# A change to a kernel

A Trainium2 kernel in raw Bass. Each change is traced through the code before it is run; then its result is given, and at the end why.

## The inputs

From the reference program:

~~~python
kernel_name = 'mk_adj_resnorm_d1_adj_r2_406f9f'
_drawn_inputs = setup_inputs
def setup_inputs(seed: int=0):
    np.random.seed(seed)
    _w = jnp.asarray
    def _rec_inputs():
        import jax
        import jax.numpy as jnp
        _gk = jax.random.key(seed)
        x = -0.0001538 + 1 * jax.random.normal(jax.random.fold_in(_gk, 1), (32, 256, 384), jnp.float32)
        _a = jax.random.bernoulli(jax.random.fold_in(_gk, 2), 0.0078125, (32, 256, 256))
        _af = _a.astype(jnp.float32)
        _af = _af * jax.random.uniform(jax.random.fold_in(_gk, 3), (32, 256, 256), jnp.float32, 0.05, 0.999992)
        adj = _af
        return (x, adj)
    x, adj = _rec_inputs()
    def _L0_gnn_setup():
        import jax, jax.numpy as jnp
        import numpy as np
        B, N, D, H = (8, 512, 384, 12)
        HD = D // H
        def _split_heads(x):
            b, n, _ = x.shape
            return x.reshape(b, n, H, HD).transpose(0, 2, 1, 3)
        key = jax.random.key(seed)
        ks = jax.random.split(key, 10)
        input_graph = jax.random.normal(ks[0], (B, N, D), dtype=jnp.float32)
        u = jax.random.uniform(ks[1], (B, N, N), dtype=jnp.float32)
        keep = jax.random.uniform(ks[2], (B, N, N)) < 0.15
        adj = jnp.where(keep, u, 0.0)
        s = 1.0 / np.sqrt(D)
        Wq = jax.random.normal(ks[3], (D, D), dtype=jnp.float32) * s
        bq = jnp.zeros((D,), dtype=jnp.float32)
        Wk = jax.random.normal(ks[4], (D, D), dtype=jnp.float32) * s
        bk = jnp.zeros((D,), dtype=jnp.float32)
        Wv = jax.random.normal(ks[5], (D, D), dtype=jnp.float32) * s
        bv = jnp.zeros((D,), dtype=jnp.float32)
        beta = jnp.asarray(0.1, dtype=jnp.float32)
        return {'input_graph': input_graph, 'adj': adj, 'Wq': Wq, 'bq': bq, 'Wk': Wk, 'bk': bk, 'Wv': Wv, 'bv': bv, 'beta': beta}
    _L0_gnn_all = _L0_gnn_setup()
    _L0_gnn_in = {k: v for k, v in _L0_gnn_all.items() if k in ('Wq', 'bq', 'Wk', 'bk', 'Wv', 'bv', 'beta')}
    del _L0_gnn_all
    return {'x': x, 'adj': adj, 'L0_gnn_Wq': _L0_gnn_in['Wq'], 'L0_gnn_bq': _L0_gnn_in['bq'], 'L0_gnn_Wk': _L0_gnn_in['Wk'], 'L0_gnn_bk': _L0_gnn_in['bk'], 'L0_gnn_Wv': _L0_gnn_in['Wv'], 'L0_gnn_bv': _L0_gnn_in['bv'], 'L0_gnn_beta': _L0_gnn_in['beta']}
def setup_inputs(seed=0):
    import zlib
    import numpy as np
    out = dict(_drawn_inputs(seed))
    spreads = {'L0_gnn_bq': (0.0, 0.322), 'L0_gnn_bk': (0.0, 0.8), 'L0_gnn_bv': (0.0, 0.1)}
    factors = {}
    for name, (base, spread) in spreads.items():
        noise = np.random.default_rng([zlib.crc32(name.encode()), seed]).standard_normal(out[name].shape)
        drawn = base * np.exp(spread * noise) if base else spread * noise
        out[name] = jnp.asarray(drawn.astype(out[name].dtype))
    for name, factor in factors.items():
        out[name] = (out[name] * factor).astype(out[name].dtype)
    return out
~~~

## The kernel

This version passes the check below. Lines that stand in the diff are not repeated here, as marked.

~~~python
from contextlib import ExitStack
import concourse.bass as bass
from concourse import mybir
F32 = mybir.dt.float32
F32R = mybir.dt.float32r
I32 = mybir.dt.int32
ALU = mybir.AluOpType
ACT = mybir.ActivationFunctionType
P = 128
MASKED = -9.0e15
BIG = 3.0e38
EPS = 1e-5
RSQRT_SEED = 0x5F3759DF
NEWTON = 3
DMA = 16
def graph_attention_program(nc, x, adj, wq, bq, wk, bk, wv, bv, beta, out):
    B, N, D = x.shape
    HD = 32
    H = D // HD
    T = N // P
    C = D // P
# ... lines 22 to 56 stand in the diff
        act_taken.append(act_taken[-1] + (kind in ACT_JOBS))
        dve_taken.append(dve_taken[-1] + (kind in DVE_JOBS))
    x_v = x.rearrange("b (t p) d -> b p t d", p=P)
    adj_v = adj.rearrange("b (t p) k -> b p t k", p=P)
    out_v = out.rearrange("b (t p) d -> b p t d", p=P)
    ctx = ExitStack()
    with ctx:
        def sb(name, shape, dt=F32):
# ... lines 65 to 93 stand in the diff
        stats = sb("stats", [P, T, 6])
        mean_var = sb("mean_var", [P, T, 2])
        var_eps = sb("var_eps", [P, T])
        half_bits = sb("half_bits", [P, T], I32)
        rstd = sb("rstd", [P, T])
        nt_a = sb("nt_a", [P, T])
# ... lines 100 to 106 stand in the diff
        last_var, last_rstd, last_a, last_b, last_c, last_shift = (
            sb(f"last_{name}", [P, T]) for name in ("var", "rstd", "a", "b", "c", "shift"))
        o_sb = sb("o_sb", [P, 2, T, D])
        def bank(name):
            return ctx.enter_context(nc.psum_tensor(name, [P, 512], F32))
        s_bank = [bank(f"s_bank{j}") for j in range(J)]
        t_bank = [bank(f"t_bank{n}") for n in range(NT)]
        j_bank = [bank(f"j_bank{n}") for n in range(NJ)]
# ... lines 115 to 121 stand in the diff
        ident_ready = sem("ident_ready")
        bias_scaled = sem("bias_scaled")
        w_high_ready = sem("w_high_ready")
        w_low_ready = sem("w_low_ready")
        job_ready = sem("job_ready")
        taken_a = sem("taken_a")
        taken_v = sem("taken_v")
        scores_ready = sem("scores_ready")
        max_ready = sem("max_ready")
        exp_ready = sem("exp_ready")
# ... lines 132 to 137 stand in the diff
        bias_ready = sem("bias_ready")
        res_ready = sem("res_ready")
        y_ready = sem("y_ready")
        stats_ready = sem("stats_ready")
        moments_ready = sem("moments_ready")
        var_ready = sem("var_ready")
        half_ready = sem("half_ready")
        chain = sem("chain")
        normed = sem("normed")
        last_chain = sem("last_chain")
        last_normed = sem("last_normed")
        passed_v, passed_p = sem("passed_v"), sem("passed_p")
        def wait(eng, s, value):
            if value > 0:
                eng.wait_ge(s, value)
        def wait_taken(eng, r):
            wait(eng, taken_a, act_taken[r + 1])
# ... lines 155 to 175 stand in the diff
            load_adj(0)
# ... lines 177 to 192 stand in the diff
            sp.wait_ge(out_done[0], DMA * (B // 2))
            sp.wait_ge(out_done[1], DMA * (B // 2 - 1 + T))
        @block.tensor
        def _(pe):
            def project(kind, a, n, b):
                if a == 0 and kind in "QKV" and n == 0:
                    pe.wait_ge(w_high_ready, 1 + "QKV".index(kind))
                wait(pe, taken_v, dve_taken[place["X", C - 1, n] + 1])
                q = "QKV".index(kind)
                m = 0
                for wp, xp in ((w_high, xt_high), (w_high, xt_low), (w_low, xt_high)):
                    if wp is w_low and n == 0:
                        pe.wait_ge(w_low_ready, 1 + q)
                    for c in range(C):
                        if kind == "V":
                            mm = pe.matmul(b[:, 0:D], xp[:, n % 2, c, a * P:(a + 1) * P], wp[:, q, c, :],
                                           start=(m == 0), stop=(m == 3 * C - 1))
                        else:
                            mm = pe.matmul(b[:, 0:N], wp[:, q, c, a * P:(a + 1) * P], xp[:, n % 2, c, :],
                                           start=(m == 0), stop=(m == 3 * C - 1))
                        m += 1
# ... lines 214 to 237 stand in the diff
                r = place[job]
                b = j_bank[r % NJ]
                if r >= NJ:
                    wait_taken(pe, r - NJ)
                if kind == "X":
                    mm = turn_x(a, n, b)
                elif kind == "O":
                    mm = values(a, n, b)
                elif kind == "G":
                    mm = turn_heads(a, n, b)
                else:
                    mm = project(kind, a, n, b)
                mm.then_inc(job_ready, 1)
            def scores(n, g):
                wait_taken(pe, place["K", g, n])
                wait(pe, max_ready, T * (H * n + J * g))
                for t in range(T):
                    for j in range(J):
                        rows = slice(HD * j, HD * (j + 1))
                        mm = pe.matmul(s_bank[j][:, t * N:(t + 1) * N], qk[rows, n % 2, 0, g, t * P:(t + 1) * P],
                                       qk[rows, n % 2, 1, g, :], start=True, stop=True)
# ... lines 259 to 268 stand in the diff
                                          probs[:, (T * s + t) % (T * NX), k * P:(k + 1) * P], ident[:, :])
                mm.then_inc(turned, 1)
            pe.wait_ge(ident_ready, 1)
            for job in first_jobs:
                run(job)
            scores(0, 0)
            for job in second_jobs:
# ... lines 276 to 282 stand in the diff
                        if h < H - J:
                            scores(n, h // J + 1)
                        elif n + 1 < B:
                            scores(n + 1, 0)
            for job in last_jobs:
                run(job)
        @block.scalar
# ... lines 290 to 296 stand in the diff
                                         ACT.Exp, bias=neg_max[:, n % 2, t, h:h + 1], scale=-1.0,
                                         accum_out=row_sum[:, n % 2, t, h:h + 1]).then_inc(exp_ready, 1)
            def take(job):
                kind, a, n = job
                if kind not in ACT_JOBS:
                    return
                b = j_bank[place[job] % NJ]
                wait_job(act, job)
# ... lines 305 to 321 stand in the diff
                nc.scalar.activation(w_high[:, n, :, :], w_raw[:, n, :, :], ACT.Identity,
                                     scale=scale if n == 0 else 1.0).then_inc(w_high_ready, 1)
            with nc.allow_non_contiguous_dma("a few small biases"):
                for n, b in enumerate((bq, bk)):
                    act.dma_start(qk_bias[:, n, :], b.rearrange("(g p) -> p g", p=P)).then_inc(qk_bias_in, DMA)
                act.dma_start(beta_col[:, :], beta.to_broadcast([P, 1])).then_inc(small_in, DMA)
                act.dma_start(bv_row[:, :], bv.rearrange("(a d) -> a d", a=1).to_broadcast([P, D])).then_inc(small_in, DMA)
            for job in first_jobs[:C]:
                take(job)
            weights_high(0)
            act.wait_ge(bias_scaled, 1)
            take(first_jobs[C])
            weights_high(1)
            for job in first_jobs[C + 1:]:
                take(job)
            weights_high(2)
            for h in range(2):
                exps(h)
            for job in second_jobs:
                take(job)
            for n in range(B):
                for h in range(H):
# ... lines 344 to 354 stand in the diff
                dve.sem_inc(passed_v, 1)
            def maxima(s):
                n, h = s // H, s % H
                dve.wait_ge(scores_ready, s + 1)
                if h == 0:
                    dve.wait_ge(bias_ready, n + 1)
                for t in range(T):
                    wait(dve, exp_ready, T * (s - NH) + t + 1)
                    take_wait()
                    nc.vector.tensor_tensor_reduce(
                        neg_scores[:, (T * s + t) % (T * NH), :], s_bank[h % J][:, t * N:(t + 1) * N],
                        bias_sb[:, n % 2, t, :], -1.0, BIG, ALU.add, ALU.min,
                        neg_max[:, n % 2, t, h:h + 1]).then_inc(max_ready, 1)
            def take(job):
                kind, a, n = job
                if kind not in DVE_JOBS:
                    return
                b = j_bank[place[job] % NJ]
                if kind == "K":
                    wait_job(dve, job)
                    ins = nc.vector.tensor_scalar(qk[:, n % 2, 1, a, :], b[:, 0:N], qk_bias[:, 1, a:a + 1], None, ALU.add)
                elif kind == "X":
                    dve.wait_ge(taken_a, act_taken[place[job] + 1])
                    ins = nc.vector.tensor_tensor(xt_low[:, n % 2, a, :], b[:, 0:N], xt_high[:, n % 2, a, :].bitcast(F32),
                                                  ALU.subtract)
# ... lines 380 to 406 stand in the diff
                    dve.wait_ge(y_ready, n + 1)
                nc.vector.bn_stats(stats[:, t, :], y_sb[:, t, :]).then_inc(stats_ready, 1)
            def gather_moments(n):
                wait(dve, normed, T * n)
                for t in range(T):
                    dve.wait_ge(stats_ready, T * n + t + 1)
                    take_wait()
                    nc.vector.bn_aggr(mean_var[:, t, :], stats[:, t, :]).then_inc(moments_ready, 1)
            def seed(n):
                dve.wait_ge(var_ready, n + 1)
                nc.vector.tensor_scalar(half_bits[:, :], var_eps[:, :].bitcast(I32), 1, None,
                                        ALU.logical_shift_right).then_inc(half_ready, 1)
            def norm_last():
                step = [0]
                def link(ins):
                    step[0] += 1
                    ins.then_inc(last_chain, 1)
                    dve.wait_ge(last_chain, step[0])
# ... lines 425 to 431 stand in the diff
                        ins.then_inc(last_chain, 1)
                        step[0] += 1
                link(ins)
                for t in range(T):
                    ins = nc.vector.bn_aggr(last_mean_var[:, t, :], last_stats[:, t, :])
                    if t < T - 1:
                        ins.then_inc(last_chain, 1)
                        step[0] += 1
                link(ins)
                link(nc.vector.tensor_scalar(last_var[:, :], last_mean_var[:, :, 1], 1.0, EPS, ALU.mult, ALU.add))
                link(nc.vector.tensor_scalar(last_half[:, :], last_var[:, :].bitcast(I32), 1, None,
                                             ALU.logical_shift_right))
                link(nc.vector.tensor_scalar(last_rstd[:, :].bitcast(I32), last_half[:, :], -1.0, float(RSQRT_SEED),
                                             ALU.mult, ALU.add))
                for _ in range(NEWTON):
                    link(nc.vector.tensor_tensor(last_a[:, :], last_rstd[:, :], last_rstd[:, :], ALU.mult))
                    link(nc.vector.tensor_tensor(last_b[:, :], last_a[:, :], last_var[:, :], ALU.mult))
                    link(nc.vector.tensor_scalar(last_c[:, :], last_b[:, :], -0.5, 1.5, ALU.mult, ALU.add))
                    link(nc.vector.tensor_tensor(last_rstd[:, :], last_rstd[:, :], last_c[:, :], ALU.mult))
                link(nc.vector.tensor_tensor(last_shift[:, :], last_mean_var[:, :, 0], last_rstd[:, :], ALU.mult))
                dve.wait_ge(out_done[1], DMA * (B // 2 - 1))
                take_wait()
                for t in range(T):
                    nc.vector.tensor_scalar(o_sb[:, 1, t, :], last_y[:, t, :], last_rstd[:, t:t + 1],
                                            last_shift[:, t:t + 1], ALU.mult, ALU.subtract).then_inc(last_normed, 1)
            def weights_low(n):
                dve.wait_ge(w_high_ready, n + 1)
                if n == 0:
                    ins = nc.vector.scalar_tensor_tensor(w_low[:, n, :, :], w_raw[:, n, :, :], scale,
                                                         w_high[:, n, :, :].bitcast(F32), ALU.mult, ALU.subtract)
                else:
                    ins = nc.vector.tensor_tensor(w_low[:, n, :, :], w_raw[:, n, :, :], w_high[:, n, :, :].bitcast(F32),
                                                  ALU.subtract)
                ins.then_inc(w_low_ready, 1)
            for job in first_jobs[:C]:
                take(job)
            dve.wait_ge(qk_bias_in, 2 * DMA)
            nc.vector.tensor_scalar(qk_bias[:, 0, :], qk_bias[:, 0, :], scale, None, ALU.mult).then_inc(bias_scaled, 1)
            weights_low(0)
            edges(0)
            weights_low(1)
            for job in first_jobs[C:]:
                take(job)
            maxima(0)
# ... lines 476 to 484 stand in the diff
                for h in range(H):
# ... lines 486 to 492 stand in the diff
                            if ahead < B * H:
                                maxima(ahead)
                    if h == 0 and n + 1 < B:
                        edges(n + 1)
                    if h % J == 0:
                        if h > 0:
# ... lines 499 to 514 stand in the diff
            def take_wait():
                pool.sem_inc(passed_p, 1)
            nc.gpsimd.memset(ident[:, :], 0.0).then_inc(ident_zero, 1)
            pool.wait_ge(ident_zero, 1)
            nc.gpsimd.affine_select(out=ident[:, :], in_=ident[:, :], compare_op=ALU.not_equal, fill=1.0, base=0,
                                    pattern=[[-1, P]], channel_multiplier=1).then_inc(ident_ready, 1)
            pool.wait_ge(small_in, 2 * DMA)
            def bias(n):
                pool.wait_ge(adj_in[n % 2], (n // 2 + 1) * DMA)
                wait(pool, bias_ready, n)
                take_wait()
                nc.gpsimd.tensor_scalar(adj_beta[:, :, :], adj_sb[:, n % 2, :, :], 0.0, beta_col[:, 0:1],
# ... lines 527 to 545 stand in the diff
                    step[0] += 1
                    ins.then_inc(chain, 1)
                    pool.wait_ge(chain, CHAIN * n + step[0])
                    take_wait()
                pool.wait_ge(moments_ready, T * (n + 1))
                take_wait()
                nc.gpsimd.tensor_scalar(var_eps[:, :], mean_var[:, :, 1], 1.0, EPS, ALU.mult, ALU.add).then_inc(var_ready, 1)
                pool.wait_ge(var_ready, n + 1)
                pool.wait_ge(half_ready, n + 1)
                take_wait()
                link(nc.gpsimd.tensor_scalar(rstd[:, :].bitcast(I32), half_bits[:, :], -1.0, float(RSQRT_SEED),
                                             ALU.mult, ALU.add))
                for _ in range(NEWTON):
                    link(nc.gpsimd.tensor_tensor(nt_a[:, :], rstd[:, :], rstd[:, :], ALU.mult))
                    link(nc.gpsimd.tensor_tensor(nt_b[:, :], nt_a[:, :], var_eps[:, :], ALU.mult))
                    link(nc.gpsimd.tensor_scalar(nt_c[:, :], nt_b[:, :], -0.5, 1.5, ALU.mult, ALU.add))
                    link(nc.gpsimd.tensor_tensor(rstd[:, :], rstd[:, :], nt_c[:, :], ALU.mult))
                link(nc.gpsimd.tensor_tensor(shift[:, :], mean_var[:, :, 0], rstd[:, :], ALU.mult))
                assert step[0] == CHAIN
                wait(pool, out_done[n % 2], (n // 2) * DMA)
                take_wait()
                for t in range(T):
                    nc.gpsimd.tensor_scalar(o_sb[:, n % 2, t, :], y_sb[:, t, :], rstd[:, t:t + 1], shift[:, t:t + 1],
                                            ALU.mult, ALU.subtract).then_inc(normed, 1)
            bias(0)
            residual(0)
# ... lines 572 to 583 stand in the diff
    import concourse.bacc as _bacc
    from concourse import mybir as _mybir
    from concourse.bass_utils import run_bass_kernel_spmd as _run
    nc = _bacc.Bacc("TRN2", target_bir_lowering=False, num_devices=1)
    arrays, args = {}, []
    for name in _INS:
        a = _np.ascontiguousarray(inputs[name])
        if a.ndim == 0 or name.endswith("beta"):
            a = a.reshape(1, 1)
        arrays[f"in_{name}_dram"] = a
        args.append(nc.dram_tensor(f"in_{name}_dram", a.shape, _mybir.dt.from_np(a.dtype), kind="ExternalInput").ap())
    shape = inputs["x"].shape
    args.append(nc.dram_tensor("out_0_dram", shape, _mybir.dt.float32, kind="ExternalOutput").ap())
    graph_attention_program(nc, *args)
    r = _run(nc, [arrays], core_ids=[0])
    return r.results[0]["out_0_dram"]
~~~

## The check

Each version is built for the chip and then run in the instruction-level simulator with its race detector on. The run must end, and the outputs must be finite and agree with the reference within bounds. A version can fail by a data race, a semaphore race, a deadlock, NaN or inf, wrong values, a read of memory that it has not written, or a refusal by the build. The simulator fills memory that was never written with NaN and refuses most reads of bytes that still belong to an earlier tile.

## Change 1, to the kernel above

~~~diff
--- before.py
+++ after.py
@@ -22,35 +22,57 @@
     G = D // P
     J = P // HD
     NH = 4
-    NX = 8
+    NX = 6
+    XB = 5
+    HV = 8
     NT = 2
     NJ = 2
     NP = 8
     CHAIN = 4 * NEWTON + 2
     scale = float(HD) ** -0.5
+    def by_blocks(n, h):
+        return n < B - 1 and h < HV
     def jobs_of(n, h):
-        jobs = {
-            0: (("O", 2, n - 1),),
-            1: (("Q", 0, n + 1),),
-            2: (("G", 2, n - 1), ("K", 0, n + 1)),
-            3: (("V", 0, n + 1),),
-            4: (("O", 0, n),),
-            5: (("X", 0, n + 2), ("Q", 1, n + 1)),
-            6: (("G", 0, n), ("K", 1, n + 1)),
-            7: (("X", 1, n + 2), ("Q", 2, n + 1)),
-            8: (("O", 1, n),),
-            9: (("X", 2, n + 2), ("K", 2, n + 1)),
-            10: (("G", 1, n),),
-            11: (("V", 1, n + 1),),
-        }.get(h, ())
-        return tuple(job for job in jobs if 0 <= job[2] < B)
+        if n < B - 1:
+            jobs = {
+                0: (("O", 1, n - 2),),
+                1: (("Q", 0, n + 1),),
+                2: (("G", 1, n - 2), ("K", 0, n + 1)),
+                3: (("V", 0, n + 1),),
+                4: (("O", 2, n - 1),),
+                5: (("X", 0, n + 2), ("Q", 1, n + 1)),
+                6: (("G", 2, n - 1), ("K", 1, n + 1)),
+                7: (("X", 1, n + 2), ("Q", 2, n + 1)),
+                8: (("O", 0, n - 1),),
+                9: (("X", 2, n + 2), ("K", 2, n + 1)),
+                10: (("G", 0, n - 1),),
+                11: (("V", 1, n + 1),),
+            }
+        else:
+            jobs = {
+                0: (("O", 1, n - 2),),
+                1: (("O", 2, n - 1),),
+                2: (("G", 1, n - 2),),
+                3: (("G", 2, n - 1),),
+                5: (("O", 0, n),),
+                7: (("G", 0, n),),
+                8: (("O", 0, n - 1),),
+                9: (("O", 1, n - 1),),
+                10: (("G", 0, n - 1), ("G", 1, n - 1)),
+                11: (("O", 1, n),),
+            }
+        return tuple(job for job in jobs.get(h, ()) if 0 <= job[2] < B)
     first_jobs = tuple(("X", c, 0) for c in range(C))
     first_jobs += tuple(("Q", g, 0) for g in range(G)) + (("K", 0, 0),)
     second_jobs = tuple(("K", g, 0) for g in range(1, G))
     second_jobs += tuple(("V", t, 0) for t in range(T)) + tuple(("X", c, 1) for c in range(C))
-    last_jobs = (("O", G - 1, B - 1), ("G", G - 1, B - 1))
+    last_jobs = (("G", 1, B - 1), ("O", 2, B - 1), ("G", 2, B - 1))
     ring = [*first_jobs, *second_jobs, *(job for n in range(B) for h in range(H) for job in jobs_of(n, h)), *last_jobs]
     place = {job: r for r, job in enumerate(ring)}
+    turned_before = [0]
+    for step in range(B * H):
+        turned_before.append(turned_before[-1] + (not by_blocks(step // H, step % H)))
+    heads_slot = {job[1:]: i % 2 for i, job in enumerate([job for job in ring if job[0] == "O"])}
     ACT_JOBS, DVE_JOBS = "QVXO", "KXG"
     act_taken, dve_taken = [0], [0]
     for kind, _, _ in ring:
@@ -65,29 +87,30 @@
             return ctx.enter_context(nc.sbuf_tensor(name, shape, dt))
         def sem(name):
             return ctx.enter_context(nc.semaphore(name))
-        w_raw = sb("w_raw", [P, 3, C, D])
+        blocks = sb("blocks", [P, 2, 2 * J, HV, T, HD])
+        w_raw = blocks[:, 1, :, :, :, :].rearrange("p k h t q -> p (k h t q)")[:, 0:3 * C * D].rearrange(
+            "p (n c d) -> p n c d", n=3, c=C)
         w_high = sb("w_high", [P, 3, C, D], F32R)
         w_low = sb("w_low", [P, 3, C, D], F32R)
         qk_bias = sb("qk_bias", [P, 2, G])
         bv_row = sb("bv_row", [P, D])
         beta_col = sb("beta_col", [P, 1])
         ident = sb("ident", [P, P])
-        x_sb = sb("x_sb", [P, 2, T, D])
+        x_sb = sb("x_sb", [P, XB, T, D])
         adj_sb = sb("adj_sb", [P, 2, T, N])
         adj_beta = sb("adj_beta", [P, T, N])
-        not_edge = sb("not_edge", [P, T, N])
         bias_sb = sb("bias_sb", [P, 2, T, N])
-        x_res = sb("x_res", [P, 2, T, D])
         xt_high = sb("xt_high", [P, 2, C, N], F32R)
         xt_low = sb("xt_low", [P, 2, C, N], F32R)
         qk = sb("qk", [P, 2, 2, G, N])
-        v_sb = sb("v_sb", [P, 2, T, D])
+        v_sb = sb("v_sb", [P, 3, T, D])
         neg_scores = sb("neg_scores", [P, T * NH, N])
         neg_max = sb("neg_max", [P, 2, T, H])
         probs = sb("probs", [P, T * NX, N])
         row_sum = sb("row_sum", [P, 2, T, H])
         inv_sum = sb("inv_sum", [P, 2, T, H])
         probs_t = sb("probs_t", [P, NP, T, N])
+        shuffled = sb("shuffled", [P, 2, T, J, HV, T, HD])
         heads_t = sb("heads_t", [P, 2, N])
         att = sb("att", [P, 2, T, D])
         y_sb = sb("y_sb", [P, T, D])
@@ -100,7 +123,6 @@
         nt_b = sb("nt_b", [P, T])
         nt_c = sb("nt_c", [P, T])
         shift = sb("shift", [P, T])
-        last_y = sb("last_y", [P, T, D])
         last_stats = sb("last_stats", [P, T, 6])
         last_mean_var = sb("last_mean_var", [P, T, 2])
         last_half = sb("last_half", [P, T], I32)
@@ -115,7 +137,7 @@
         w_in = [sem(f"w_in{n}") for n in range(3)]
         qk_bias_in = sem("qk_bias_in")
         small_in = sem("small_in")
-        x_in = [sem(f"x_in{n}") for n in range(2)]
+        x_in = [sem(f"x_in{n}") for n in range(XB)]
         adj_in = [sem(f"adj_in{n}") for n in range(2)]
         out_done = [sem(f"out_done{n}") for n in range(2)]
         ident_zero = sem("ident_zero")
@@ -132,6 +154,8 @@
         turned = sem("turned")
         probs_t_v = sem("probs_t_v")
         probs_t_a = sem("probs_t_a")
+        blocks_ready = sem("blocks_ready")
+        shuffled_in = [sem(f"shuffled_in{n}") for n in range(2)]
         inv_ready = sem("inv_ready")
         not_edge_ready = sem("not_edge_ready")
         adj_beta_ready = sem("adj_beta_ready")
@@ -155,21 +179,44 @@
             wait(eng, taken_v, dve_taken[r + 1])
         def wait_job(eng, job):
             eng.wait_ge(job_ready, place[job] + 1)
-        def by_scalar(h):
-            return h % 3 == 1
-        act_copied = [sum(by_scalar(h % H) for h in range(s)) for s in range(B * H + 1)]
-        def wait_copied(eng, s):
-            wait(eng, probs_t_a, act_copied[s])
-            wait(eng, probs_t_v, s - act_copied[s])
+        def by_scalar(i):
+            return i < J * (B - 1) or i % 2 == 1
+        act_copied = [sum(by_scalar(i) for i in range(m)) for m in range(turned_before[-1] + 1)]
+        def wait_copied(eng, m):
+            wait(eng, probs_t_a, act_copied[m])
+            wait(eng, probs_t_v, m - act_copied[m])
+        def reader(i):
+            n, h = (i // J, HV + i % J) if i < J * (B - 1) else (B - 1, i - J * (B - 1))
+            return "O", h // J, n
+        def wait_probs_free(eng, s):
+            if s >= NX:
+                before = s - NX
+                if by_blocks(before // H, before % H):
+                    wait(eng, blocks_ready, before + 1 - turned_before[before])
+                else:
+                    wait(eng, turned, turned_before[before + 1])
         block = ctx.enter_context(nc.Block())
         @block.sync
         def _(sp):
             def load_w(n):
                 sp.dma_start(w_raw[:, n, :, :], (wq, wk, wv)[n].rearrange("(c p) n -> p c n", p=P)).then_inc(w_in[n], DMA)
             def load_x(n):
-                sp.dma_start(x_sb[:, n % 2, :, :], x_v[n]).then_inc(x_in[n % 2], DMA)
+                wait(sp, y_ready, n - XB + 1)
+                sp.dma_start(x_sb[:, n % XB, :, :], x_v[n]).then_inc(x_in[n % XB], DMA)
             def load_adj(n):
+                wait(sp, bias_ready, n - 1)
                 sp.dma_start(adj_sb[:, n % 2, :, :], adj_v[n]).then_inc(adj_in[n % 2], DMA)
+            def shuffle(n):
+                sp.wait_ge(blocks_ready, HV * (n + 1))
+                if n >= 2:
+                    wait_job(sp, ("O", 1, n - 2))
+                for c in range(J):
+                    for a in range(J):
+                        src = blocks[HD * a:HD * (a + 1), n % 2, c:2 * J:J, :, :, :]
+                        sp.dma_start(shuffled[HD * c:HD * (c + 1), n % 2, :, a, :, :, :], src).then_inc(shuffled_in[n % 2], DMA)
+            def store(n):
+                sp.wait_ge(normed, T * (n + 1))
+                sp.dma_start(out_v[n], o_sb[:, n % 2, :, :]).then_inc(out_done[n % 2], DMA)
             load_x(0)
             load_w(0)
             load_w(1)
@@ -177,16 +224,19 @@
             load_w(2)
             load_x(1)
             load_adj(1)
-            for n in range(B):
-                if n + 2 < B:
-                    wait_job(sp, ("X", C - 1, n))
-                    sp.wait_ge(res_ready, n + 1)
-                    load_x(n + 2)
-                    sp.wait_ge(bias_ready, n + 1)
-                    load_adj(n + 2)
-                if n >= 1:
-                    sp.wait_ge(normed, T * n)
-                    sp.dma_start(out_v[n - 1], o_sb[:, (n - 1) % 2, :, :]).then_inc(out_done[(n - 1) % 2], DMA)
+            load_x(2)
+            load_x(3)
+            load_adj(2)
+            for n in range(B - 1):
+                shuffle(n)
+                if n + 4 < B:
+                    load_x(n + 4)
+                if n + 3 < B:
+                    load_adj(n + 3)
+                if n >= 2:
+                    store(n - 2)
+            store(B - 3)
+            store(B - 2)
             for t in range(T):
                 sp.wait_ge(last_normed, t + 1)
                 sp.dma_start(out_v[B - 1, :, t, :], o_sb[:, 1, t, :]).then_inc(out_done[1], DMA)
@@ -214,24 +264,30 @@
                 return mm
             def turn_x(c, n, b):
                 if c == 0:
-                    pe.wait_ge(x_in[n % 2], (n // 2 + 1) * DMA)
-                for t in range(T):
-                    mm = pe.transpose(b[:, t * P:(t + 1) * P], x_sb[:, n % 2, t, c * P:(c + 1) * P], ident[:, :])
+                    pe.wait_ge(x_in[n % XB], (n // XB + 1) * DMA)
+                for t in range(T):
+                    mm = pe.transpose(b[:, t * P:(t + 1) * P], x_sb[:, n % XB, t, c * P:(c + 1) * P], ident[:, :])
                 return mm
             def values(g, n, b):
-                wait_copied(pe, H * n + J * (g + 1))
-                if g == 0:
-                    wait(pe, taken_a, act_taken[place["V", T - 1, n] + 1])
+                if by_blocks(n, J * g):
+                    pe.wait_ge(shuffled_in[n % 2], (n // 2 + 1) * J * J * DMA)
+                else:
+                    wait_copied(pe, turned_before[H * n + J * (g + 1)])
+                wait(pe, taken_a, act_taken[place["V", T - 1, n] + 1])
                 for k in range(T):
                     for j in range(J):
                         h = J * g + j
-                        mm = pe.matmul(b[HD * j:HD * (j + 1), 0:N], v_sb[:, n % 2, k, h * HD:(h + 1) * HD],
-                                       probs_t[:, (H * n + h) % NP, k, :], start=(k == 0), stop=(k == T - 1))
+                        if by_blocks(n, h):
+                            probs_k = shuffled[:, n % 2, k, :, h, :, :]
+                        else:
+                            probs_k = probs_t[:, turned_before[H * n + h] % NP, k, :]
+                        mm = pe.matmul(b[HD * j:HD * (j + 1), 0:N], v_sb[:, n % 3, k, h * HD:(h + 1) * HD],
+                                       probs_k, start=(k == 0), stop=(k == T - 1))
                 return mm
             def turn_heads(g, n, b):
                 wait(pe, taken_a, act_taken[place["O", g, n] + 1])
                 for t in range(T):
-                    mm = pe.transpose(b[:, t * P:(t + 1) * P], heads_t[:, (G * n + g) % 2, t * P:(t + 1) * P], ident[:, :])
+                    mm = pe.transpose(b[:, t * P:(t + 1) * P], heads_t[:, heads_slot[g, n], t * P:(t + 1) * P], ident[:, :])
                 return mm
             def run(job):
                 kind, a, n = job
@@ -259,10 +315,11 @@
                         if t == T - 1:
                             mm.then_inc(scores_ready, 1)
             def turn(s):
+                i = turned_before[s]
                 pe.wait_ge(exp_ready, T * (s + 1))
-                if s >= NT:
-                    wait_copied(pe, s - NT + 1)
-                b = t_bank[s % NT]
+                if i >= NT:
+                    wait_copied(pe, i - NT + 1)
+                b = t_bank[i % NT]
                 for t in range(T):
                     for k in range(T):
                         mm = pe.transpose(b[:, k * N + t * P:k * N + (t + 1) * P],
@@ -276,7 +333,8 @@
                 run(job)
             for n in range(B):
                 for h in range(H):
-                    turn(H * n + h)
+                    if not by_blocks(n, h):
+                        turn(H * n + h)
                     for job in jobs_of(n, h):
                         run(job)
                     if h % J == 0:
@@ -290,7 +348,7 @@
         def _(act):
             def exps(s):
                 n, h = s // H, s % H
-                wait(act, turned, s - NX + 1)
+                wait_probs_free(act, s)
                 for t in range(T):
                     act.wait_ge(max_ready, T * s + t + 1)
                     nc.scalar.activation(probs[:, (T * s + t) % (T * NX), :], neg_scores[:, (T * s + t) % (T * NH), :],
@@ -305,17 +363,22 @@
                 if kind == "Q":
                     ins = nc.scalar.activation(qk[:, n % 2, 0, a, :], b[:, 0:N], ACT.Identity, bias=qk_bias[:, 0, a:a + 1])
                 elif kind == "V":
-                    ins = nc.scalar.activation(v_sb[:, n % 2, a, :], b[:, 0:D], ACT.Identity)
+                    ins = nc.scalar.activation(v_sb[:, n % 3, a, :], b[:, 0:D], ACT.Identity)
                 elif kind == "X":
                     ins = nc.scalar.activation(xt_high[:, n % 2, a, :], b[:, 0:N], ACT.Identity)
                 else:
-                    ins = nc.scalar.activation(heads_t[:, (G * n + a) % 2, :], b[:, 0:N], ACT.Identity)
+                    heads, values = heads_t[:, heads_slot[a, n], :], b[:, 0:N]
+                    if by_blocks(n, J * a):
+                        heads = heads.rearrange("p (t a q) -> p a t q", t=T, a=J)
+                        values = values.rearrange("p (a t q) -> p a t q", t=T, a=J)
+                    ins = nc.scalar.activation(heads, values, ACT.Identity)
                 ins.then_inc(taken_a, 1)
             def copy_turned(s):
-                act.wait_ge(turned, s + 1)
-                if s >= NP:
-                    wait_job(act, ("O", (s - NP) % H // J, (s - NP) // H))
-                nc.scalar.activation(probs_t[:, s % NP, :, :], t_bank[s % NT][:, :].rearrange("p (k q) -> p k q", k=T),
+                i = turned_before[s]
+                act.wait_ge(turned, i + 1)
+                if i >= NP:
+                    wait_job(act, reader(i - NP))
+                nc.scalar.activation(probs_t[:, i % NP, :, :], t_bank[i % NT][:, :].rearrange("p (k q) -> p k q", k=T),
                                      ACT.Identity).then_inc(probs_t_a, 1)
             def weights_high(n):
                 act.wait_ge(w_in[n], DMA)
@@ -344,11 +407,12 @@
                     s = H * n + h
                     if s + 2 < B * H:
                         exps(s + 2)
-                    if by_scalar(h):
+                    if not by_blocks(n, h) and by_scalar(turned_before[s]):
                         copy_turned(s)
                     for job in jobs_of(n, h):
                         take(job)
-            take(last_jobs[0])
+            for job in last_jobs:
+                take(job)
         @block.vector
         def _(dve):
             def take_wait():
@@ -380,27 +444,33 @@
                 else:
                     wait_job(dve, job)
                     dve.wait_ge(inv_ready, G * n + a + 1)
-                    if a == 0:
-                        wait(dve, y_ready, n - 1)
+                    wait(dve, y_ready, n - 1)
                     ins = nc.vector.tensor_tensor(
                         att[:, n % 2, :, a * P:(a + 1) * P].rearrange("p t (j d) -> p t j d", j=J),
                         b[:, 0:N].rearrange("p (t j d) -> p t j d", t=T, j=J),
                         inv_sum[:, n % 2, :, J * a:J * (a + 1)].unsqueeze(3).to_broadcast([P, T, J, HD]), ALU.mult)
                 ins.then_inc(taken_v, 1)
             def copy_turned(s):
-                dve.wait_ge(turned, s + 1)
-                if s >= NP:
-                    wait_job(dve, ("O", (s - NP) % H // J, (s - NP) // H))
-                nc.vector.tensor_copy(probs_t[:, s % NP, :, :], t_bank[s % NT][:, :].rearrange(
+                i = turned_before[s]
+                dve.wait_ge(turned, i + 1)
+                if i >= NP:
+                    wait_job(dve, reader(i - NP))
+                nc.vector.tensor_copy(probs_t[:, i % NP, :, :], t_bank[i % NT][:, :].rearrange(
                     "p (k q) -> p k q", k=T)).then_inc(probs_t_v, 1)
+            def turn_blocks(n, h):
+                dve.wait_ge(exp_ready, T * (H * n + h + 1))
+                if h == 0 and n >= 2:
+                    dve.wait_ge(shuffled_in[n % 2], n // 2 * J * J * DMA)
+                slot = T * (H * n + h) % (T * NX)
+                nc.vector.transpose(blocks[:, n % 2, :, h, :, :].rearrange("p k t q -> p t k q"),
+                                    probs[:, slot:slot + T, :].rearrange("p t (k q) -> p t k q", q=HD)).then_inc(blocks_ready, 1)
             def invert(n, g):
                 dve.wait_ge(exp_ready, T * (H * n + J * (g + 1)))
                 nc.vector.reciprocal(inv_sum[:, n % 2, :, J * g:J * (g + 1)],
                                      row_sum[:, n % 2, :, J * g:J * (g + 1)]).then_inc(inv_ready, 1)
             def edges(n):
                 dve.wait_ge(adj_in[n % 2], (n // 2 + 1) * DMA)
-                wait(dve, bias_ready, n)
-                nc.vector.tensor_scalar(not_edge[:, :, :], adj_sb[:, n % 2, :, :], 0.0, MASKED,
+                nc.vector.tensor_scalar(bias_sb[:, n % 2, :, :], adj_sb[:, n % 2, :, :], 0.0, MASKED,
                                         ALU.is_le, ALU.mult).then_inc(not_edge_ready, 1)
             def moments(n, t):
                 if t == 0:
@@ -425,7 +495,8 @@
                     take_wait()
                 dve.wait_ge(taken_v, dve_taken[-1])
                 dve.wait_ge(res_ready, B)
-                link(nc.vector.tensor_tensor(last_y[:, :, :], att[:, 1, :, :], x_res[:, 1, :, :], ALU.add))
+                last_y = att[:, (B - 1) % 2, :, :]
+                link(nc.vector.tensor_tensor(last_y, last_y, x_sb[:, (B - 1) % XB, :, :], ALU.add))
                 for t in range(T):
                     ins = nc.vector.bn_stats(last_stats[:, t, :], last_y[:, t, :])
                     if t < T - 1:
@@ -476,9 +547,9 @@
             take(second_jobs[0])
             maxima(1)
             take(second_jobs[1])
+            weights_low(2)
             for s in range(2, J):
                 maxima(s)
-            weights_low(2)
             for job in second_jobs[2:]:
                 take(job)
             for n in range(B):
@@ -486,7 +557,9 @@
                     s = H * n + h
                     if h % J in (1, 2) and s + 3 < B * H:
                         maxima(s + 3)
-                    if not by_scalar(h):
+                    if by_blocks(n, h):
+                        turn_blocks(n, h)
+                    elif not by_scalar(turned_before[s]):
                         copy_turned(s)
                     if h % J == 3:
                         for ahead in (s + 3, s + 4):
@@ -499,16 +572,22 @@
                             invert(n, h // J - 1)
                         elif n >= 1:
                             invert(n - 1, G - 1)
-                    if h == 8 and n >= 1:
+                    if h == 8 and n >= 2:
                         for t in range(T):
-                            moments(n - 1, t)
-                        gather_moments(n - 1)
-                    if h == 9 and n >= 1:
-                        seed(n - 1)
+                            moments(n - 2, t)
+                        gather_moments(n - 2)
+                    if h == 9 and n >= 2:
+                        seed(n - 2)
                     for job in jobs_of(n, h):
                         take(job)
             invert(B - 1, G - 1)
-            take(last_jobs[1])
+            take(last_jobs[0])
+            for t in range(T):
+                moments(B - 2, t)
+            gather_moments(B - 2)
+            seed(B - 2)
+            for job in last_jobs[1:]:
+                take(job)
             norm_last()
         @block.gpsimd
         def _(pool):
@@ -527,19 +606,18 @@
                                         ALU.max, ALU.mult).then_inc(adj_beta_ready, 1)
                 pool.wait_ge(adj_beta_ready, n + 1)
                 pool.wait_ge(not_edge_ready, n + 1)
-                wait(pool, max_ready, T * H * (n - 1))
-                nc.gpsimd.tensor_tensor(bias_sb[:, n % 2, :, :], adj_beta[:, :, :], not_edge[:, :, :],
+                nc.gpsimd.tensor_tensor(bias_sb[:, n % 2, :, :], adj_beta[:, :, :], bias_sb[:, n % 2, :, :],
                                         ALU.add).then_inc(bias_ready, 1)
             def residual(n):
-                pool.wait_ge(x_in[n % 2], (n // 2 + 1) * DMA)
-                wait(pool, y_ready, n - 1)
-                nc.gpsimd.tensor_tensor(x_res[:, n % 2, :, :], x_sb[:, n % 2, :, :],
+                pool.wait_ge(x_in[n % XB], (n // XB + 1) * DMA)
+                pool.wait_ge(job_ready, place["X", C - 1, n] + 1)
+                nc.gpsimd.tensor_tensor(x_sb[:, n % XB, :, :], x_sb[:, n % XB, :, :],
                                         bv_row[:, :].unsqueeze(1).to_broadcast([P, T, D]), ALU.add).then_inc(res_ready, 1)
             def add_residual(n):
-                pool.wait_ge(taken_v, dve_taken[place["G", G - 1, n] + 1])
+                pool.wait_ge(taken_v, max(dve_taken[place["G", g, n] + 1] for g in range(G)))
                 pool.wait_ge(res_ready, n + 1)
                 wait(pool, normed, T * n)
-                nc.gpsimd.tensor_tensor(y_sb[:, :, :], att[:, n % 2, :, :], x_res[:, n % 2, :, :], ALU.add).then_inc(y_ready, 1)
+                nc.gpsimd.tensor_tensor(y_sb[:, :, :], att[:, n % 2, :, :], x_sb[:, n % XB, :, :], ALU.add).then_inc(y_ready, 1)
             def layer_norm(n):
                 step = [0]
                 def link(ins):
@@ -572,12 +650,14 @@
             for n in range(B):
                 if n + 1 < B:
                     bias(n + 1)
-                if n >= 1:
-                    add_residual(n - 1)
+                if n >= 2:
+                    add_residual(n - 2)
                 if n + 1 < B:
                     residual(n + 1)
-                if n >= 1:
-                    layer_norm(n - 1)
+                if n >= 2:
+                    layer_norm(n - 2)
+            add_residual(B - 2)
+            layer_norm(B - 2)
 _INS = ["x", "adj", "L0_gnn_Wq", "L0_gnn_bq", "L0_gnn_Wk", "L0_gnn_bk", "L0_gnn_Wv", "L0_gnn_bv", "L0_gnn_beta"]
 def kernel(**inputs):
     import numpy as _np
~~~

### Trace

1. The diff, hunk by hunk.
- Constants and jobs: NX 8→6, XB=5, HV=8; O and G move up to two batches later; batch 31 gets its own table; `turned_before` and `heads_slot` are new.
- Buffers: `blocks`, with `w_raw` now a view of its slot 1; `x_sb` has 5 slots; `v_sb` has 3; `shuffled` is new; `not_edge`, `x_res` and `last_y` go.
- Semaphores: `x_in` becomes five; `blocks_ready` and `shuffled_in[2]` are new.
- Helpers: `by_scalar`, `wait_copied`, `reader`, `wait_probs_free`.
- Sync: `load_x` waits on `y_ready`, `load_adj` on `bias_ready`; `shuffle` and `store` are new.
- Tensor: X reads `n % XB`, `values` takes two sources, `turn` is indexed by `turned_before`.
- Scalar: permuted head copy, `probs_t` indices, last jobs.
- Vector: `turn_blocks`, in-place `edges`, later moments, `weights_low(2)` moved up.
- GpSimd: in-place bias and residual, `add_residual` two batches late.

2. Sizes: B=32, N=256, D=384, T=2, C=G=3, H=12, J=4. Does SBUF hold it? Bytes per partition: blocks 32768, w_high and w_low 27648, qk_bias, bv_row, beta and ident 2076, x_sb 15360, adj_sb 4096, adj_beta 2048, bias_sb 4096, xt pair 12288, qk 12288, v_sb 9216, neg_scores 8192, probs 12288, probs_t 16384, shuffled 32768, heads_t 2048, att 6144, y_sb 3072, o_sb 6144. The three [2,T,H] tensors take 576 and the statistics about 240. The sum is about 209,740. The Trainium skill's SBUF page gives about 208 KiB usable, 212,992 bytes, so some 3.2 KB remain. Rounding of some forty tensors to 32 bytes would still fit.

3. `w_raw` in slot 1: 3·3·384 = 3456 of 8·8·2·32 = 4096 elements. Can `turn_blocks(1, 0)` overwrite weights still being read? `weights_low(2)` is earlier on the vector queue than the maxima whose `max_ready` the exps wait for, and `turn_blocks(1, 0)` waits `exp_ready`, so the vector read is done; `weights_low(2)` waits `w_high_ready` 3, so scalar readers are done as well. Moving it before `maxima(2)` needs only `weights_high(2)`, which scalar reaches after the first jobs. Those jobs need K0 taken, already earlier on vector. No cycle.

4. Layout of the block path. The vector transpose works on 32×32 blocks. With probs row t·128+32a+p and key 32k+q, it yields blocks[32a+q, k, h, t, p]. `src = blocks[HD * a:HD * (a + 1), n % 2, c:2 * J:J` picks k=c and c+4, landing at partition 32c+q, chunk 0 or 1. Key 128·kk+32c+q agrees with the row order of `v_sb`. Columns come out as (a t q); scalar reads `"p (a t q) -> p a t q"` and writes `"p (t a q) -> p a t q"`, which restores t·128+32a+q. Each matmul streams 256 columns, and the 16 DMAs cover all 128 partitions and both chunks. DMA partitions are in dim 0 on both sides.

5. Is `blocks`/`shuffled` reuse ordered? `shuffle(0)` waits `blocks_ready` 8; `shuffle(30)` waits 248. `turn_blocks(n, 0)` for n=2 waits `shuffled_in[0]` 256, exactly 16 DMAs × 16; n=30 waits 15·256, before `shuffle(30)` can be issued. `shuffle(n)` also waits `wait_job(sp, ("O", 1, n - 2))`; O0 of that batch is earlier on the tensor queue. Can a partial sum satisfy the tensor wait? It asks (n//2+1)·256, the full total of everything issued, so it cannot.

6. `probs`, six slots: `exps(6)` has before=0, a block head, and asks `blocks_ready` 1. `exps(14)` has before=8 and asks `turned` 1. `exps(18)` has before=12 and asks `blocks_ready` 12+1−4=9, correct. Scalar at step s needs step s−4 consumed, which vector or tensor has passed without needing `exps(s+2)`.

7. `probs_t`: i=8 (batch 2, head 8) waits O2 of batch 0, run at batch 1 h4. In batch 31, i=124 waits O2(29), run at batch 30 h4; i=128 waits O2(30), at batch 31 h1; i=132 waits O0(31), at h5. Each reader is earlier than the turn concerned. In 124..135 the copies alternate engines, and `wait_copied` counts both.

8. `heads_t`: in ordinary batches O and G alternate. In batch 31 the O order is O1(29), O2(30), O0(31), O0(30), O1(30), O1(31), O2(31). Does any O reuse a slot before its G? The required G jobs are at h2, h3, h7, h10 and h10, each before the reuser. The head copy waits the O job, which is behind that G in tensor order. `v_sb` slot (n+1)%3 is written after V at h3, past O1(n−2) at h0.

9. Removed waits. `bias` dropped `max_ready`: now `edges(n+1)` overwrites the slot on vector, the engine that ran the maxima of batch n−1, and it comes behind the `exp_ready` wait of `turn_blocks(n, 0)`, whose exps waited `max_ready`; `maxima(11)` of a batch is issued at its h7. GpSimd waits `not_edge_ready`. The old GpSimd write is covered by the `bias_ready` that maxima waited on. `load_adj(n)` waits `bias_ready` n−1, so both readers of adj n−2 are done.

10. `x_sb`: residual waits X of c=2 by `job_ready`, so transposes read raw x. Reload of n waits `y_ready` n−4, i.e. batch n−5 consumed. Slot 1 holds batch 31 for `norm_last`, which waits `res_ready` 32. `att`: every G now waits `y_ready` n−1, and `add_residual` takes the maximum over G jobs, needed because G1 is last in ordinary batches.

11. Does the sync queue close a cycle? At n=1, `load_x(5)` waits `add_residual(0)`, needing G1(0) at batch 2 h2; the adj it delays, batch 4, is first needed at batch 3 h0. At n=2, `load_x(6)` needs G1(1) at batch 3 h2, and delayed `load_adj(5)` serves batch 4 h0. `store(0)` needs moments at batch 2 h8. Shuffle 3 then still precedes batch 4 h8. GpSimd at batch n runs bias before `add_residual(n-2)`, and its adj came from a sync trip that waited only `add_residual(n-3)`. That order is acyclic.

12. Tail: stores 0..28 in the loop, then 29 and 30. `layer_norm(30)` waits `out_done[0]` 240, given by stores 0..28 even. `norm_last` waits `out_done[1]` 240, given by 1..29 odd. The final waits, 256 and 272, match. `moments(30)` needs G0 and G1 of 30, at h10, before it on vector. `invert` precedes every G, G0(31) at h7 after h4 included.

13. Operand forms: the transpose has three free dims in and out, float32; the in-place adds use identical access patterns. The Trainium skill does not say how many dims the transpose accepts. That is the open build risk, with the SBUF margin. No fault was traced. The riskiest new access is the DMA read and reuse of `blocks`, closed by `sp.wait_ge(blocks_ready, HV * (n + 1))` and the `shuffled_in` wait in `turn_blocks`. The forecast is a pass.

Verdict before the run: it passes the check (chance of passing: 77 in 100).

### Result

The version passed the check. It also gave the right result on a Trainium2 chip.

## Why change 1 passed

A near version deadlocked:

~~~text
DeadlockException: Deadlock detected!
simulate(): machine quiescent with 9 timeline(s) still parked — deadlock:
  Core 0: DVE waits for PE, PE waits for DVE.
  Core 0: DVE is stuck at I-15450 (TensorCopy, kernel.py:458): job_ready (Sem119) is 540 and must be >= 541. PE I-7788 (Matmult, kernel.py:284) would add 1, but comes 9 instructions after I-7779, where PE is stuck; 3 more instructions would add to it.
  Core 0: PE is stuck at I-7779 (EventSemaphore, just before kernel.py:284): taken_v (Sem121) is 284 and must be >= 285. DVE I-15454 (TensorTensor, kernel.py:448) would add 1, but comes 2 instructions after I-15450, where DVE is stuck; 3 more instructions would add to it.
[cut]
~~~

From that version to this one:

~~~diff
--- before.py
+++ after.py
@@ -28,5 +28,5 @@
     NT = 2
     NJ = 2
-    NP = 6
+    NP = 8
     CHAIN = 4 * NEWTON + 2
     scale = float(HD) ** -0.5
~~~

The tightest place is the reuse of `probs_t` in batch 31, where all twelve heads go through `turn` and `O` jobs of three batches mix. Each copy waits by `wait_job(..., reader(i - NP))`, and `NP = 8` keeps that reader earlier in the tensor queue. At h = 10, i = 134, so the reader is that of i = 126: O0(31), issued at h = 5.

With `NP = 6`, i = 134 waits for the reader of 128, O1(31), which is issued at h = 11. Its ring place is 540 of 544, so the copy needs `job_ready` 541, as the message prints. O1(31) uses the same bank as place 538, G0(30), and `wait_taken(pe, r - NJ)` wants `taken_v` 285: of 288 vector jobs, G1(30), G1(31) and G2(31) come later. The vector queue issues `copy_turned` at h = 10 before `take(job)`, so the take of G0(30) stands behind the stuck TensorCopy. That is the printed DVE–PE cycle; the job names are inferred from these counts.

The rule comes from the code: a copy may wait only for a job that does not need a later instruction of the copying engine. The reported chip run also gave the right result.

The trace in hindsight. The forecast was right. Step 7 decided it: it checks `probs_t` reuse in batch 31 and finds each reader earlier. It spells out i = 124, 128 and 132, but not i = 134, where the near version stopped.

Step 11 is false in "waited only add_residual(n-3)": that sync trip, n−2, also passes `shuffle(n-2)`, which waits `blocks_ready` 8(n−1), and `load_adj(n+1)`, which waits `bias_ready` n. The order is still acyclic. Step 3 is false in "Those jobs need K0 taken": before `weights_high(2)` the scalar engine takes only X and Q jobs, and Q2 stands at place 5, before K0 at place 6. What the Q jobs need from vector are the X takes, `bias_scaled` and `weights_low(0)`, which are also earlier on that queue, so there is still no cycle.

The byte sum of step 2 recounts to 209,740. The result settles both doubts of step 13: the build accepted the three-free-dim transpose and the space. No verdict step rested on left-out lines.

To carry over. When a change reorders the jobs that free a slot ring, compute for every reuse in the irregular last batch which job it waits for, and check that this job does not need something the waiting engine issues later.
